# A change to a kernel

A Trainium2 kernel in raw Bass. Each change is traced through the code before it is run; then its result is given, and at the end why.

## The inputs

From the reference program:

~~~python
kernel_name = 'mk_seq_postln_d1_jaxref_r4_e3fa3f'
~~~

The reference program's inputs, by name, type and shape:

~~~text
L0_attn_x: float32 [4, 1024, 256]
L0_attn_w_wave: float32 [256, 24]
L0_attn_b_wave: float32 [24]
L0_attn_w_query: float32 [256, 128]
L0_attn_b_query: float32 [128]
L0_attn_key_weight: float32 [16]
L0_attn_w_se1: float32 [256, 64]
L0_attn_b_se1: float32 [64]
L0_attn_w_se2: float32 [64, 256]
L0_attn_b_se2: float32 [256]
L0_attn_w_out: float32 [256, 256]
L0_ffn_ln1_w: float32 [256]
L0_ffn_ln1_b: float32 [256]
L0_ffn_w_qkv: float32 [256, 768]
L0_ffn_w_proj: float32 [256, 256]
L0_ffn_ln2_w: float32 [256]
L0_ffn_ln2_b: float32 [256]
L0_ffn_gate_w: float32 [256, 8]
L0_ffn_gate_b: float32 [8]
L0_ffn_w1: float32 [8, 256, 1024]
L0_ffn_w2: float32 [8, 1024, 256]
~~~

## The kernel

This version passes the check below. Parts that the changes do not touch are left out, as marked.

~~~python
import concourse.bass as bass
from concourse import mybir
from contextlib import ExitStack
F32 = mybir.dt.float32
BF16 = mybir.dt.bfloat16
I32 = mybir.dt.int32
U16 = mybir.dt.uint16
ALU = mybir.AluOpType
ACT = mybir.ActivationFunctionType
AX = mybir.AxisListType
P = 128
B, L, C = 4, 1024, 256
TOKENS = B * L
TILES = TOKENS // P
BT = L // P
KC = C // P
# ... lines 17 to 19 left out
NW = 3 * WH + WH * POS
SE = C // 4
H, DK = 16, 16
E, HID = 8, 1024
MT = TILES + E - 1
REGION = TOKENS + P
ROW = 2 * C + 4
EPS = 1e-5
class Chain:
    def __init__(self, eng, sem, base=0):
        self.eng, self.sem, self.base, self.n = eng, sem, base, 0
# ... lines 31 to 34 left out
    def wait(self, n=None):
        self.eng.wait_ge(self.sem, self.base + (self.n if n is None else n))
# ... lines 37 to 39 left out
def build(nc, io, dr):
    with ExitStack() as top:
        sems = {}
        def sem(name):
            assert name not in sems
            sems[name] = top.enter_context(nc.semaphore(name))
            return sems[name]
        def sb(ctx, name, shape, dt=F32):
            return ctx.enter_context(nc.sbuf_tensor(name, shape, dt))
        def ps(ctx, name, shape, dt=F32):
            return ctx.enter_context(nc.psum_tensor(name, shape, dt))
# ... lines 51 to 58 stand in the diff
            par["lpos"] = sb(wave, "par_lpos", [P, TILES])
            par["alpha"] = sb(wave, "par_alpha", [P, TILES, WH])
# ... lines 61 to 69 stand in the diff
        w_in = sem("experts_in")
# ... lines 71 to 79 stand in the diff
        with ExitStack() as ctx:
            project_and_route(nc, sem, lambda *a: sb(ctx, *a), lambda *a: ps(ctx, *a), io, dr, ident, projs, projs_in, expert, at, first_in, first_loaded,
                              [(s, 32 * (B * H // 2 // 4)) for s in y_out], row, row_in, w1, w1_in)
        with ExitStack() as ctx:
            experts(nc, sem, lambda *a: sb(ctx, *a), lambda *a: ps(ctx, *a), io, dr, ident, w2, projs, expert, at, row, row_in, w1, w1_in)
def constants(nc, sem, ident, identb):
    zeroed, made = sem("ident_zeroed"), sem("ident_made")
    with nc.Block() as block:
        @block.gpsimd
        def _(pool):
            nc.gpsimd.memset(ident[:], 0.0).then_inc(zeroed, 1)
            pool.wait_ge(zeroed, 1)
            nc.gpsimd.affine_select(out=ident[:], in_=ident[:], compare_op=ALU.not_equal, fill=1.0, base=0,
                                    pattern=[[-1, P]], channel_multiplier=1).then_inc(made, 1)
        @block.vector
        def _(dve):
            dve.wait_ge(made, 1)
            nc.vector.tensor_copy(identb[:], ident[:])
# ... lines 98 to 106 left out
def project_waves(nc, sem, sb, ps, io, ident, kw, tanhs, qk):
# ... lines 108 to 110 left out
    bias = sb("pw_bias", [P, NW])
# ... lines 112 to 116 left out
    w_in, x_in = sem("wave_w_in"), [sem(f"wave_x_in{i}") for i in range(2)]
    turned, evac, mm = sem("wave_x_turned"), sem("wave_xT_ready"), sem("wave_projected")
    biased, silued, tanhed, qprod, qkd = (sem("wave_" + n) for n in ("biased", "silued", "tanhed", "qk_products", "qk_summed"))
# ... lines 120 to 124 left out
    with nc.Block() as block:
        @block.sync
        def _(sp):
            for b in range(B):
                if b >= 2:
                    sp.wait_ge(turned, b - 1)
                sp.dma_start(xb[b % 2][:], x[b]).then_inc(x_in[b % 2], 16)
        @block.scalar
        def _(a):
# ... lines 134 to 158 left out
        def _(pe):
# ... lines 160 to 182 left out
        def _(dve):
# ... lines 184 to 208 left out
def wave_normalisers(nc, sem, sb, par, tanhs, qk, dr):
    NK = REACH + 1
    mean = sb("wn_sum", [P, TILES, 3])
    steps = sb("wn_steps", [P, STEPS])
    ks = sb("wn_ks", [P, NK])
# ... lines 214 to 235 left out
    with nc.Block() as block:
        @block.gpsimd
        def _(pool):
            nc.gpsimd.iota(lpos[:], pattern=[[0, B], [P, BT]], base=0, channel_multiplier=1,
                           allow_small_or_imprecise_dtypes=True).then_inc(consts, 1)
            nc.gpsimd.iota(steps[:], pattern=[[1, STEPS]], base=-REACH, channel_multiplier=0,
                           allow_small_or_imprecise_dtypes=True).then_inc(consts, 1)
            nc.gpsimd.iota(ks[:], pattern=[[1, NK]], base=0, channel_multiplier=0,
                           allow_small_or_imprecise_dtypes=True).then_inc(consts, 1)
            nc.gpsimd.iota(far[:], pattern=[[-1, NK]], base=1000, channel_multiplier=0,
                           allow_small_or_imprecise_dtypes=True).then_inc(consts, 1)
        @block.vector
        def _(dve):
# ... lines 249 to 294 left out
        def _(a):
            a.wait_ge(asked, 1)
            nc.scalar.activation(big[:], big2[:], ACT.Exp).then_inc(acted, 1)
            nc.scalar.activation(env[:], tk[:], ACT.Exp, scale=-1.0).then_inc(acted, 1)
            a.wait_ge(asked, 2)
            nc.scalar.activation(m2[:], lnD[:], ACT.Ln).then_inc(acted, 1)
def wave_sampling(nc, sem, sb, ps, io, dr, ident, identb, par, later, later_in):
    MAGIC = 1.5 * 2.0 ** 23
    NEAR, EDGE = 2, 16
# ... lines 304 to 322 left out
    RING = 3
# ... lines 324 to 332 left out
    with ExitStack() as ctx:
# ... lines 334 to 345 left out
        rows = sb(ctx, "ws_rows", [P, L + 2 * EDGE])
        ot = [sb(ctx, f"ws_ot{i}", [P, G * P]) for i in range(2)]
        pA = [ps(ctx, f"ws_pA{i}", [P, 8 * P]) for i in range(RING)]
# ... lines 349 to 353 left out
        ready, full, free, mm, acc_out = (sem("ws_" + n) for n in ("exp", "chunk_full", "chunk_free", "products", "acc_out"))
        ot_out = [sem(f"ws_ot_out{i}") for i in range(2)]
        x = io["L0_attn_x"].rearrange("b (t p) c -> b p t c", p=P)
        outT = dr["outT"].rearrange("(q p) n -> q p n", p=P)
# ... lines 358 to 363 left out
        with nc.Block() as block, nc.allow_non_contiguous_dma(reason="per-channel vectors"):
# ... lines 365 to 424 left out
            def _(a):
                a.sem_inc(ready, READY0)
                a.sem_inc(acc_out, OUT0)
                def locate(n, g, r):
                    t = slice(n * G + r, n * G + r + 1)
                    a.wait_ge(rounded, n * G + r + 1)
                    nc.scalar.activation(raw[r % 2][:, 0:width[g][r]], mrows(g, r), ACT.Identity,
                                         bias=par["mid"][:, t], scale=par["invf"][:, t]).then_inc(raw_ready, 1)
                def place(n, g, r):
                    w, t = width[g][r], slice(n * G + r, n * G + r + 1)
                    a.wait_ge(rounded, ROUNDED0 + n * G + r + 1)
                    nc.scalar.activation(pos[r % 2][:, 0:w], step[r % 2][:, 0:w], ACT.Identity,
                                         bias=par["lpos"][:, t], scale=par["freq"][:, t]).then_inc(placed, 1)
                def exps(n, g, h):
# ... lines 439 to 441 left out
                    for r in range(G):
# ... lines 443 to 445 left out
                        nc.scalar.activation(A[:, h % QUAD, cols(g, r)], KB[g][:, cols(g, r)], ACT.Exp,
                                             bias=par["beta"][:, t, h], scale=par["alpha"][:, t, h]).then_inc(ready, 1)
# ... lines 448 to 479 left out
            def _(dve):
# ... lines 481 to 548 left out
            def _(pe):
# ... lines 550 to 604 left out
                def unit(n, g, first, last):
                    for q in range(UCH):
                        turn(n, g, q // NCH - 1 if q >= NCH else None, q % NCH)
                        if q in AT1 and not first:
# ... lines 609 to 613 left out
                unit(0, 0, True, False)
                for i in range(B - 1):
                    unit(i * 2 + 1, 1, False, False)
                    unit(i * 2 + 2, 0, False, False)
# ... lines 618 to 623 stand in the diff
    ln_w, ln_b = sb("gp_lnw", [P, KC]), sb("gp_lnb", [P, KC])
    loads = [(wse1[:], io["L0_attn_w_se1"].rearrange("(k p) n -> p k n", p=P)),
             (wse2[0:SE], io["L0_attn_w_se2"].rearrange("s (k p) -> s k p", p=P)),
             (wse2[SE:], io["L0_attn_w_se2"].rearrange("s (k p) -> s k p", p=P)),
             (wout[:], io["L0_attn_w_out"].rearrange("(k p) n -> p k n", p=P)),
             (wqkv[:], io["L0_ffn_w_qkv"].rearrange("(k p) n -> p k n", p=P)),
             (bse1[0:SE], io["L0_attn_b_se1"].rearrange("(s o) -> s o", o=1)),
             (bse1[SE:], io["L0_attn_b_se1"].rearrange("(s o) -> s o", o=1)),
             (bse2[:], io["L0_attn_b_se2"].rearrange("(k p) -> p k", p=P)),
# ... lines 633 to 639 stand in the diff
    EXCITES = 2 * KC
    CHUNKS = TOKENS // N
    PARTS = 6
    wse1, wse2, wout, wqkv, bse1, bse2, ln_w, ln_b = weights
    hb2 = sb("gp_hb2", [P, KC])
    oT, xc = sb("gp_oT", [P, 2, KC, N]), sb("gp_x", [P, T, C])
    s1, th, gated = sb("gp_s1", [P, HALF]), sb("gp_th", [P, KC, N]), sb("gp_gated", [P, KC, N])
    so, res, y0, n1 = sb("gp_so", [P, T, C]), sb("gp_res", [P, T, C]), sb("gp_y0", [P, T, C]), sb("gp_n1", [P, T, C])
    st, mv = sb("gp_st", [P, T, 6]), sb("gp_mv", [P, T, 2])
    eps, power = sb("gp_eps", [P, T]), sb("gp_power", [P, T])
    seen = sb("gp_seen", [P, 1])
    ve, rs, vn, rs2 = (sb("gp_" + n, [P, T]) for n in ("ve", "rs", "vn", "rs2"))
    zT = sb("gp_zT", [P, KC, N])
# ... lines 653 to 659 stand in the diff
    added, stats, aggred, inv, y0d, n1d, turned, zd = (sem("gp_" + n) for n in ("added", "stats", "aggr", "rstd", "y0", "n1", "turned", "z"))
    part, hi, left, midd, lo, vd = (sem("gp_" + n) for n in ("part", "hi", "rest", "mid", "lo", "v"))
    y_out, v_out, waited = sem("gp_y_out"), sem("gp_v_out"), sem("gp_waited")
    s_out = [sem(f"gp_split_out{i}") for i in range(4)]
    INV = 6
    oT_d = dr["outT"].rearrange("(k p) n -> p k n", p=P)
    x_d = io["L0_attn_x"].rearrange("b l c -> (b l) c")
    WAITS = 16 * (len(weights) + 2)
    def tokens(d, i):
        return d[bass.ds(i * N, N), :].rearrange("(t p) c -> p t c", p=P)
    def ahead(eng, chunk):
        chunk(0, None, True)
        chunk(1, 0, True)
        for i in range(2, CHUNKS - 1):
            chunk(i, i - 1, True)
        chunk(CHUNKS - 1, CHUNKS - 2, False)
    with nc.Block() as block, nc.allow_non_contiguous_dma(reason="per-channel vectors"):
        @block.sync
        def _(sp):
            def load_sums(i):
                if i >= 2:
                    sp.wait_ge(se1, i)
                sp.dma_start(oT[:, bass.ds(i % 2, 1), :, :].rearrange("p o k n -> p (o k) n"), oT_d[:, :, bass.ds(i * N, N)]).then_inc(o_in, 16)
# ... lines 683 to 685 left out
            def store_split(c, q):
                sp.wait_ge(lo, c * 4 + q + 1)
                dst = dr["qs"] if q < 2 else dr["ks"]
                sp.dma_start(dst.rearrange("s (k p) n -> k p s n", p=P)[q % 2, :, :, bass.ds(c * N, N)],
                             split[q][:]).then_inc(s_out[q], 16)
# ... lines 691 to 699 stand in the diff
                if i + 2 < CHUNKS:
                    load_sums(i + 2)
                sp.wait_ge(y0d, i * T + T)
                sp.dma_start(tokens(dr["y0"], i), y0[:]).then_inc(y_out, 16)
                if prev is not None:
# ... lines 705 to 708 left out
            sp.wait_ge(se1, 1)
            load_sums(1)
            chunk(0, None)
# ... lines 712 to 717 stand in the diff
            sp.wait_ge(y_out, 16 * CHUNKS)
            sp.wait_ge(v_out, 16 * CHUNKS)
            for q in range(4):
                sp.wait_ge(s_out[q], 16 * CHUNKS)
        @block.scalar
        def _(a):
            a.wait_ge(half, 1)
            def gate_in(i):
# ... lines 726 to 738 stand in the diff
                nc.scalar.activation(so[:], pO[:], ACT.Silu, scale=0.5).then_inc(silu3, 1)
            def z(i):
                a.wait_ge(turned, i + 1)
                for k in range(KC):
                    nc.scalar.activation(zT[:, k, :], pA[:, k, :], ACT.Identity, bias=ln_b[:, k:k + 1],
                                         scale=ln_w[:, k:k + 1]).then_inc(zd, 1)
            def top(c, q):
                a.wait_ge(part, c * PARTS + q + 1)
                a.wait_ge(s_out[q], c * 16)
                a.activation(split[q][:, 0, :], pQ[q % 3][:], ACT.Copy, scale=DK ** -0.5 if q < 2 else 1.0).then_inc(hi, 1)
                a.wait_ge(left, c * 4 + q + 1)
                a.activation(split[q][:, 1, :], rest[q][:], ACT.Copy).then_inc(midd, 1)
            def values(c, q):
                a.wait_ge(part, c * PARTS + q + 1)
                a.wait_ge(v_out, c * 16)
# ... lines 754 to 779 left out
        def _(dve):
            v = nc.vector
            dve.wait_ge(w_in, WAITS)
            v.tensor_scalar(hb2[:], bse2[:], 0.5, None, ALU.mult).then_inc(half, 1)
            def remain(c, q):
# ... lines 785 to 787 left out
                v.scalar_tensor_tensor(out=rest[q][:], in0=pQ[q % 3][:], scalar=DK ** -0.5 if q < 2 else 1.0,
                                       in1=split[q][:, 0, :], op0=ALU.mult, op1=ALU.subtract).then_inc(left, 1)
            def low(c, q):
                dve.wait_ge(midd, c * 4 + q + 1)
                v.tensor_tensor(split[q][:, 2, :], rest[q][:], split[q][:, 1, :], ALU.subtract).then_inc(lo, 1)
            def gate_sums(i):
                dve.wait_ge(tanhed, i * KC + KC)
                if i:
                    dve.wait_ge(outed, i)
# ... lines 797 to 803 stand in the diff
                dve.wait_ge(added, i + 1)
                for t in range(T):
                    v.bn_stats(st[:, t, :], res[:, t, :]).then_inc(stats, 1)
                dve.wait_ge(stats, i * T + T)
# ... lines 808 to 815 stand in the diff
                    dve.wait_ge(y_out, i * 16)
# ... lines 817 to 822 stand in the diff
                    v.tensor_scalar(n1[:, t, :], y0[:, t, :], rs2[:, t:t + 1], None, ALU.mult).then_inc(n1d, 1)
                if prev is not None:
# ... lines 825 to 843 stand in the diff
            g.memset(eps[:], EPS).then_inc(ones, 1)
# ... lines 845 to 850 stand in the diff
                pool.wait_ge(n1d, i * T)
                c.link(g.tensor_tensor(ve[:], mv[:, :, 1], eps[:], ALU.add))
                c.link(g.tensor_tensor(rs[:], ve[:], power[:], ALU.pow))
                c.link(g.tensor_tensor(vn[:], mv[:, :, 1], rs[:], ALU.mult))
                c.link(g.tensor_tensor(ve[:], vn[:], rs[:], ALU.mult))
                c.link(g.tensor_tensor(vn[:], ve[:], eps[:], ALU.add))
                c.link(g.tensor_tensor(rs2[:], vn[:], power[:], ALU.pow))
            for i in range(CHUNKS):
                chunk(i)
        @block.tensor
        def _(pe):
            pe.wait_ge(w_in, WAITS)
            def parts(c, q):
                pe.wait_ge(zd, c * KC + KC)
# ... lines 865 to 873 left out
                else:
                    for t in range(2):
                        for k in range(KC):
                            tile = 2 * (q - 4) + t
                            last = nc.tensor.matmul(pQ[q % 3][:, t * C:(t + 1) * C], zT[:, k, tile * P:(tile + 1) * P],
                                                    wqkv[:, k, 2 * C:3 * C], start=(k == 0), stop=(k == KC - 1))
                last.then_inc(part, 1)
            def squeeze(i):
# ... lines 882 to 922 stand in the diff
                        last = nc.tensor.transpose(pA[:, k, t * P:(t + 1) * P], n1[:, t, k * P:(k + 1) * P], ident[:])
                last.then_inc(turned, 1)
# ... lines 925 to 965 stand in the diff
            return k % BANKS if k < 4 * BT // BANKS * BANKS else k - 4 * BT // BANKS * BANKS
        def since(w, k):
            for back in range(1, 2 * BANKS):
                if bank((k - back) % (4 * BT)) == bank(k):
                    return None if isinstance(w, int) and w * 4 * BT + k < back else w * (4 * BT) + k - back + 1
        def beside(w, u, s):
            ahead, m = (1, (BT - TURN + s) * PER) if s < TURN else (2, (s - TURN) * PER)
# ... lines 973 to 980 stand in the diff
            for u in range(RING):
                unit(u, 0, u)
            with eng.Fori(1, UNITS // RING - 1) as i:
# ... lines 984 to 988 left out
        def _(sp):
# ... lines 990 to 992 left out
            def load(i, u):
                b, pair = place(i, u)
                def part(d, n):
                    return d[n, bass.ds(pair * (2 * DK), 2 * DK), bass.ds(b * L, L)].rearrange("(h d) n -> d h n", d=DK)
                for n, (pq, pk) in enumerate(STACK):
                    rows = slice(n * DK, (n + 1) * DK)
                    sp.dma_start(qst[u][rows, :, :], part(dr["qs"], pq)).then_inc(ld[u], 16)
                    sp.dma_start(kst[u][rows, :, :], part(dr["ks"], pk)).then_inc(ld[u], 16)
                sp.dma_start(vst[u][:].rearrange("p t h d -> p t (h d)"),
                             dr["v"][bass.ds(b * L, L), bass.ds(pair * (4 * DK), 4 * DK)].rearrange("(t p) n -> p t n", p=P)).then_inc(v_in[u], 16)
            def store_top(w, u):
                sp.wait_ge(split, w * TOPS + TOPS)
                for n in range(3):
                    sp.dma_start(qst[u][ROWS + n:ROWS + n + 1, :, :].rearrange("o h (t n) -> o (h t) n", t=BT),
                                 top3[u % 2][:, n, :]).then_inc(rows_in, 16)
            def store_y(w, i, u):
                b, pair = place(i, u - 1)
                sp.wait_ge(yd, w + 1)
                y = dr["Y"][bass.ds(b * L, L), bass.ds(pair * (2 * DK), 4 * DK)].rearrange("(x t p) c -> x p t c", x=2, p=P)
                src = yn[u // 2][:].rearrange("p (t x) q c -> p t x (q c)", x=2)
                for x in range(2):
                    sp.dma_start(y[x], src[:, :, x, :]).then_inc(y_out[u // 2], 16)
            def unit(w, i, u):
                first, left = isinstance(w, int) and w == 0, not isinstance(w, int) or w + 3 < UNITS
                if left and not first:
                    sp.wait_ge(pv, PV0 + w * BT)
                    load(i if u == 0 else i + 1, (u + 3) % RING)
                if u % 2:
                    q, hc = u // 2, HID // P // 2
                    sp.dma_start(w2[:, q * hc:(q + 1) * hc, bass.ds(i, 1), :],
                                 io["L0_ffn_w2"][bass.ds(i, 1), q * hc * P:(q + 1) * hc * P, :].rearrange("e (t p) n -> p t e n", p=P)).then_inc(w_in, 16)
                elif not first:
# ... lines 1025 to 1034 stand in the diff
            units(sp, unit)
            per_batch = H // 2 // RING
            for n in range(2):
                sp.wait_ge(y_out[n], 32 * per_batch)
            chunk = slice(0, first_in[0].shape[1] * P)
            sp.dma_start(first_in[0][:], dr["Y"][chunk, :].rearrange("(t p) c -> p t c", p=P)).then_inc(first_loaded[0], 16)
            sp.dma_start(first_in[1][:], dr["y0"][chunk, :].rearrange("(t p) c -> p t c", p=P)).then_inc(first_loaded[1][0], 16)
            store_y(UNITS - 1, UNITS // RING - 1, RING - 1)
            for n in range(2):
# ... lines 1044 to 1053 stand in the diff
                a.wait_ge(pv, PV0 + (w + 1) * BT)
                a.wait_ge(oT, w)
                a.copy(oe[:], pacc[:]).then_inc(oed, 1)
            def unit(w, i, u):
                for s in range(BT):
                    for k in range(4 * s, 4 * s + 4):
                        a.wait_ge(scored, w * (4 * BT) + k + 1)
                        a.wait_ge(pv, w * BT + s + 1)
                        a.activation(pt[k // 2 % 4][:, k % 2, :], pst[bank(k)][:], ACT.Exp).then_inc(exped, 1)
                    if s == 0 and not (isinstance(w, int) and w == 0):
                        out(w - 1)
            units(a, unit)
            out(UNITS - 1)
        @block.vector
        def _(dve):
            v = nc.vector
            def maximum(w, u, m):
                dve.wait_ge(mxmm, w * MAXIMA + m + 1)
                v.reduce_max(mx[u % 2][:, m // 2, m % 2:m % 2 + 1], pmx[bank(m)][:], AX.X).then_inc(red, 1)
            def tops(w, u):
                dve.wait_ge(red, (w + 1) * MAXIMA)
                v.tensor_tensor(top_[:], mx[u % 2][:, :, 0], mx[u % 2][:, :, 1], ALU.max).then_inc(topped, 1)
            def split_tops(w, u, link):
                t = top3[u % 2]
                if link == 0:
                    dve.wait_ge(topT, w + 1)
                    ins = (v.tensor_scalar(t[:, 0, :], negT, -1.0, None, ALU.mult))
                elif link == 1:
                    dve.wait_ge(split, w * TOPS + link)
                    ins = (v.scalar_tensor_tensor(out=tail[:], in0=negT, scalar=-1.0, in1=t[:, 0, :], op0=ALU.mult, op1=ALU.subtract))
                elif link == 2:
                    dve.wait_ge(split, w * TOPS + link)
                    ins = (v.tensor_copy(t[:, 1, :], tail[:]))
                else:
                    dve.wait_ge(split, w * TOPS + link)
                    ins = (v.tensor_tensor(t[:, 2, :], tail[:], t[:, 1, :], ALU.subtract))
                ins.then_inc(split, 1)
# ... lines 1091 to 1093 left out
            def normalise(w, i, u):
# ... lines 1095 to 1097 left out
                v.tensor_tensor(yn[u // 2][:, :, u % 2, :].rearrange("p t (h d) -> p t h d", h=2), pm[:, :, :, 0:DK],
                                rden[:].unsqueeze(3).to_broadcast([P, 8, 2, DK]), ALU.mult).then_inc(yd, 1)
            def unit(w, i, u):
                first = isinstance(w, int) and w == 0
                for s in range(BT):
                    ms = beside(w, u, s)
                    for n in range(PER):
                        if ms:
                            maximum(*ms[n])
                        if s == 2 and not first:
# ... lines 1108 to 1110 left out
                                normalise(w - 1, i if u else i - 1, (u - 1) % RING)
                        if turns(w):
                            if s == TURN - 1 and n == PER - 1:
                                tops(w + 1, u + 1)
# ... lines 1115 to 1126 stand in the diff
        @block.tensor
        def _(pe):
            def maximum(w, u, m):
                h, nt, kh = m // (2 * BT), m // 2 % BT, m % 2
                if m == 0:
                    pe.wait_ge(ld[u], (w // RING + 1) * LOADS)
                if since(w, m) is not None:
                    pe.wait_ge(red, since(w, m))
                nc.tensor.matmul(pmx[bank(m)][:], qst[u][0:ROWS, h, nt * P:(nt + 1) * P],
                                 kst[u][0:ROWS, h, kh * HALF:(kh + 1) * HALF], start=True, stop=True).then_inc(mxmm, 1)
            def turn_tops(w):
                pe.wait_ge(topped, w + 1)
                nc.tensor.transpose(negT, top_[:], ident[:]).then_inc(topT, 1)
            def turn_out(w):
                pe.wait_ge(oed, w + 1)
# ... lines 1142 to 1161 left out
            def unit(w, i, u):
                first = isinstance(w, int) and w == 0
                pe.wait_ge(rows_in, (w + 1) * 48)
                pe.wait_ge(v_in[u], (i + 1) * 16)
                for s in range(BT):
                    ms = beside(w, u, s)
                    k, n = 4 * s, 0
                    for what in ORDER:
# ... lines 1170 to 1172 left out
                        elif what == "M":
                            if ms:
                                maximum(*ms[n])
                            n += 1
                        elif what == "V":
                            if s:
                                values(w, u, s - 1)
                            elif not first:
                                values(w - 1, (u - 1) % RING, BT - 1)
                            if s == 2 and not first:
                                if turns(w - 1):
                                    pe.wait_ge(split, (w + 1) * TOPS)
                                turn_out(w - 1)
                            if s == TURN and turns(w):
                                if not first:
# ... lines 1188 to 1197 stand in the diff
            pe.wait_ge(yd, UNITS - 1)
            turn_out(UNITS - 1)
def projection_weights(sb, io):
    wp, gw, gb = sb("pg_wproj", [P, KC, C]), sb("pg_gw", [P, KC, E]), sb("pg_gb", [P, E])
# ... lines 1202 to 1208 left out
def project_and_route(nc, sem, sb, ps, io, dr, ident, weights, w_in, expert, at, first_in, first_loaded, y_out, first_rows, rows_in, w1, w1_in):
    SIZES = [4] * (TILES // 4 - 1) + [2, 2]
    FIRST = [sum(SIZES[:i]) for i in range(len(SIZES) + 1)]
    CHUNKS = len(SIZES)
    T = max(SIZES)
    N = T * P
# ... lines 1215 to 1219 left out
    RING = 4
    rows = [sb(f"pg_rows{i}", [P, T, ROW]) for i in range(RING)]
    logits = sb("pg_logits", [P, T, E])
    top1, eq, m8, first = sb("pg_max", [P, T]), sb("pg_eq", [P, T, E]), sb("pg_m8", [P, T, E]), sb("pg_first", [P, T])
    hot, lower, ones = sb("pg_hot", [P, T, E], BF16), sb("pg_lower", [P, P], BF16), sb("pg_ones", [P, P], BF16)
# ... lines 1225 to 1229 left out
    below, earlier = sb("pg_below", [1, E, E]), sb("pg_earlier", [1, E, E])
# ... lines 1231 to 1233 left out
    st, mv, seen = sb("pg_st", [P, T, 6]), sb("pg_mv", [P, T, 2]), sb("pg_seen", [P, 1])
    eps, root, rs, shift = sb("pg_eps", [P, 1]), *(sb("pg_" + n, [P, T]) for n in ("root", "rs", "shift"))
    pY, pO, pN, pG = ps("pg_pY", [P, KC, N]), ps("pg_pO", [P, T, C]), ps("pg_pN", [P, KC, N]), ps("pg_pG", [P, T, E])
# ... lines 1237 to 1244 left out
    turned, yTd, outed, added, stats, waited, aggred, rooted, inv, n2d, nT, zd, gated = (sem("pg_" + n) for n in (
# ... lines 1246 to 1255 left out
    with nc.Block() as block, nc.allow_non_contiguous_dma(reason="per-channel vectors"):
        @block.sync
        def _(sp):
# ... lines 1259 to 1282 left out
        def _(pool):
# ... lines 1284 to 1328 left out
        def _(a):
# ... lines 1330 to 1335 left out
            def scale(i):
# ... lines 1337 to 1339 left out
                for k in range(KC):
                    a.activation(zT[:, k, 0:SIZES[i] * P], pN[:, k, 0:SIZES[i] * P], ACT.Identity, bias=ln_b[:, k:k + 1],
                                 scale=ln_w[:, k:k + 1]).then_inc(zd, 1)
# ... lines 1343 to 1348 left out
            def normalise(i):
# ... lines 1350 to 1353 left out
                for t in range(SIZES[i]):
                    a.activation(rows[i % RING][:, t, 0:C], x2[i % 2][:, t, :], ACT.Identity, bias=shift[:, t:t + 1],
                                 scale=rs[:, t:t + 1]).then_inc(n2d, 1)
# ... lines 1357 to 1371 left out
        def _(dve):
# ... lines 1373 to 1529 left out
def experts(nc, sem, sb, ps, io, dr, ident, w2, weights, expert, at, row, row_in, w1, w1_in):
    HC = HID // P
    ln_w, ln_b = weights[3:5]
    ROWS, WBUFS, OUTS = len(row), len(w1), 4
    xo = [sb(f"ex_out{i}", [P, C]) for i in range(OUTS)]
    x, st, mv, seen = sb("ex_x", [P, C]), sb("ex_st", [P, 6]), sb("ex_mv", [P, 2]), sb("ex_seen", [P, 1])
# ... lines 1536 to 1539 left out
    turned, zd, up, gelu, down, added = (sem("ex_" + n) for n in ("turned", "zT", "up", "gelu", "down", "added"))
# ... lines 1541 to 1586 left out
        def _(a):
            def norm(j):
                a.wait_ge(turned, j + 1)
                if j:
                    a.wait_ge(up, j)
                for k in range(KC):
                    a.activation(zT[:, k, :], pZ[:, k, :], ACT.Identity, bias=ln_b[:, k:k + 1], scale=ln_w[:, k:k + 1]).then_inc(zd, 1)
            norm(0)
            for j in range(MT):
                a.wait_ge(up, j + 1)
                if j >= 2:
                    a.wait_ge(down, j - 1)
                a.activation(hT[j % 2][:], pH[:], ACT.Gelu_apprx_tanh).then_inc(gelu, 1)
                if j + 1 < MT:
                    norm(j + 1)
        @block.vector
        def _(dve):
            v = nc.vector
            for j in range(MT):
                dve.wait_ge(down, j + 1)
                if j:
                    dve.wait_ge(outd, j)
                v.tensor_tensor(x[:], pY[:], row[j % ROWS][:, C:2 * C], ALU.add).then_inc(added, 1)
                dve.wait_ge(added, j + 1)
                v.bn_stats(st[:], x[:]).then_inc(stats, 1)
                dve.wait_ge(stats, j + 1)
                v.tensor_copy(seen[:], st[:, 0:1]).then_inc(waited, 1)
                v.bn_aggr(mv[:], st[:]).then_inc(aggred, 1)
                dve.wait_ge(inv, j * 2 + 2)
                if j >= OUTS:
                    n = j - OUTS
                    dve.wait_ge(sent[n % 2], n // 2 * 16 + 16)
                v.tensor_scalar(xo[j % OUTS][:], x[:], mv[:, 0:1], rs[:], ALU.subtract, ALU.mult).then_inc(outd, 1)
# ... lines 1620 to 1654 left out
SCRATCH = {
# ... lines 1656 to 1672 left out
    arrays, io = {}, {}
# ... lines 1674 to 1676 left out
        io[name] = nc.dram_tensor(f"in_{name}", list(a.shape), mybir.dt.from_np(a.dtype), kind="ExternalInput").ap()
    io["out"] = nc.dram_tensor("out_0", [B, L, C], F32, kind="ExternalOutput").ap()
    dr = {n: nc.dram_tensor(f"scratch_{n}", shape, dt, kind="Internal").ap() for n, (shape, dt) in SCRATCH.items()}
# ... lines 1680 to 1682 left out
~~~

## The check

Each version is built for the chip and then run in the instruction-level simulator with its race detector on. The run must end, and the outputs must be finite and agree with the reference within bounds. A version can fail by a data race, a semaphore race, a deadlock, NaN or inf, wrong values, a read of memory that it has not written, or a refusal by the build. The simulator fills memory that was never written with NaN and refuses most reads of bytes that still belong to an earlier tile. The race detector takes semaphore waits and drains, with what follows from them, as order. Queue order serves between TensorE's matmuls and transposes, except in the row-tile case below; on another engine it does not order a compute instruction's write after an earlier compute instruction's read, whatever the distance. It also counts as data races, when nothing orders them, two engines on one PSUM bank and 32-partition quadrant, reads included; two matmuls from different row tiles of one tiling mode into one bank and quadrant; and two Pool instructions in which different Q7 cores both read or both write the same 16 partitions, the cores being counted from each operand's start partition. A wait on an engine's compute instruction covers its earlier compute instructions. Most reads of SBUF or PSUM bytes last written under another tensor's name are refused, padding included.

## Change 1, to the kernel above

~~~diff
--- before.py
+++ after.py
@@ -51,8 +51,7 @@
         ident = sb(top, "ident", [P, P])
         identb = sb(top, "identb", [P, P], BF16)
         constants(nc, sem, ident, identb)
-        early = top.enter_context(ExitStack())
-        gates, gate_loads = gate_weights(lambda *a: sb(early, *a), io)
+        gates, gate_loads = gate_weights(lambda *a: sb(top, *a), io)
         gates_in = sem("gate_weights_in")
         with ExitStack() as wave:
             par = {n: sb(wave, "par_" + n, [P, TILES]) for n in ("freq", "phase", "invf", "mid", "kmin", "kmax")}
@@ -61,9 +60,6 @@
             par["beta"] = sb(wave, "par_beta", [P, TILES, WH])
             wave_parameters(nc, sem, sb, ps, io, dr, ident, par)
             wave_sampling(nc, sem, sb, ps, io, dr, ident, identb, par, gate_loads, gates_in)
-        with ExitStack() as ctx:
-            gate_and_project(nc, sem, lambda *a: sb(ctx, *a), lambda *a: ps(ctx, *a), io, dr, ident, gates, gates_in)
-        early.close()
         projs, proj_loads = projection_weights(lambda *a: sb(top, *a), io)
         projs_in = sem("projection_weights_in")
         w2 = sb(top, "w2", [P, HID // P, E, C])
@@ -71,9 +67,13 @@
         first_in = sb(top, "first_y", [P, 4, C]), sb(top, "first_y0", [P, 4, C])
         first_loaded = sem("pg_y_in"), [sem(f"pg_y0_in{i}") for i in range(2)]
         yn, y_out = [sb(top, f"at_yn{i}", [P, 8, 2, 2 * DK]) for i in range(2)], [sem(f"at_y_out{i}") for i in range(2)]
-        with ExitStack() as ctx:
-            attention(nc, sem, lambda *a: sb(ctx, *a), lambda *a: ps(ctx, *a), io, dr, ident, w2, w_in, proj_loads, projs_in,
-                      first_in, first_loaded, yn, y_out)
+        with ExitStack() as both:
+            att = attention_buffers(sem, lambda *a: sb(both, *a))
+            with ExitStack() as ctx:
+                gate_and_project(nc, sem, lambda *a: sb(ctx, *a), lambda *a: ps(ctx, *a), io, dr, ident, gates, gates_in, att)
+            with ExitStack() as ctx:
+                attention(nc, sem, lambda *a: sb(ctx, *a), lambda *a: ps(ctx, *a), io, dr, ident, w2, w_in, proj_loads, projs_in,
+                          first_in, first_loaded, yn, y_out, att)
         expert, at = sb(top, "expert", [1, MT], I32), sb(top, "tile_row", [1, MT], I32)
         row, row_in = [sb(top, f"ex_row{i}", [P, ROW]) for i in range(8)], [sem(f"ex_row_in{i}") for i in range(8)]
         w1, w1_in = [sb(top, f"ex_w1{i}", [P, KC, HID]) for i in range(3)], [sem(f"ex_w1_in{i}") for i in range(3)]
@@ -618,6 +618,31 @@
                 unit(2 * B - 1, 1, False, True)
                 for i in range(NJ):
                     products(2 * B - 1, 1, 1, i)
+class Scores:
+    STACK = [(0, 0), (0, 1), (1, 0), (1, 1), (0, 2), (2, 0)]
+    ROWS = DK * len(STACK)
+    FULL = ROWS + 3
+    RING = 4
+    PIECES = 2 * BT
+    MAXIMA = 2 * PIECES
+    TOPS = 4
+    TURN = 5
+    PER = MAXIMA // BT
+    EARLY = (BT - TURN) * PER
+    LOADS = 2 * len(STACK) * 16
+def attention_buffers(sem, sb):
+    a = Scores()
+    a.qst = [sb(f"at_q{i}", [a.FULL, 2, L], BF16) for i in range(a.RING)]
+    a.kst = [sb(f"at_k{i}", [a.FULL, 2, L], BF16) for i in range(a.RING)]
+    a.vst = [sb(f"at_v{i}", [P, BT, 2, 2 * DK]) for i in range(a.RING)]
+    a.mx, a.top_ = [sb(f"at_mx{i}", [P, a.PIECES, 2]) for i in range(2)], sb("at_top", [P, a.PIECES])
+    a.tail = sb("at_tail", [a.PIECES, P])
+    a.top3 = [sb(f"at_top3{i}", [a.PIECES, 3, P], BF16) for i in range(2)]
+    a.ld = [sem(f"at_load{i}") for i in range(a.RING)]
+    a.v_in = [sem(f"at_v_in{i}") for i in range(a.RING)]
+    a.one_rows, a.red, a.mxmm, a.topped, a.topT, a.split, a.rows_in = (sem("at_" + n) for n in (
+        "ones", "reduced", "maxima", "top", "topT", "top_split", "top_rows"))
+    return a
 def gate_weights(sb, io):
     wse1, wse2, wout = sb("gp_wse1", [P, KC, SE]), sb("gp_wse2", [2 * SE, KC, P]), sb("gp_wout", [P, KC, C])
     wqkv, bse1, bse2 = sb("gp_wqkv", [P, KC, 3 * C]), sb("gp_bse1", [2 * SE, 1]), sb("gp_bse2", [P, KC])
@@ -633,7 +658,7 @@
              (ln_w[:], io["L0_ffn_ln1_w"].rearrange("(k p) -> p k", p=P)),
              (ln_b[:], io["L0_ffn_ln1_b"].rearrange("(k p) -> p k", p=P))]
     return (wse1, wse2, wout, wqkv, bse1, bse2, ln_w, ln_b), loads
-def gate_and_project(nc, sem, sb, ps, io, dr, ident, weights, w_in):
+def gate_and_project(nc, sem, sb, ps, io, dr, ident, weights, w_in, att):
     T = 4
     N = T * P
     HALF = N // 2
@@ -653,7 +678,11 @@
     rest = [sb(f"gp_rest{i}", [P, N]) for i in range(4)]
     split = [sb(f"gp_split{i}", [P, 3, N], BF16) for i in range(4)]
     vb = sb("gp_v", [P, T, H, 2 * DK])
-    p1, pA, pO = ps("gp_p1", [P, HALF]), ps("gp_pA", [P, KC, N]), ps("gp_pO", [P, T, C])
+    pA, pO, pM = ps("gp_pA", [P, KC, N]), ps("gp_pO", [P, T, C]), ps("gp_pM", [P, N])
+    p1, pE = pA[:, 0, 0:HALF], pO[:].rearrange("p (h k) c -> p h k c", k=KC)
+    negT = pM[0:att.PIECES, 0:P]
+    AHEAD = 3
+    FIRST = CHUNKS - att.MAXIMA // 8
     pQ = [ps(f"gp_pQ{i}", [P, N]) for i in range(3)]
     o_in, x_in, ones, half = (sem("gp_" + n) for n in ("o_in", "x_in", "consts", "half_bias"))
     se1, silu1, se2, tanhed, gate, outed, silu3 = (sem("gp_" + n) for n in ("se1", "silu1", "se2", "tanh", "gated", "wout", "silu3"))
@@ -691,9 +720,24 @@
             def store_v(c):
                 sp.wait_ge(vd, c * 2 + 2)
                 sp.dma_start(tokens(dr["v"], c), vb[:].rearrange("p t h d -> p t (h d)")).then_inc(v_out, 16)
+            def load_scores(u):
+                done = L // N * 16
+                for q in range(4):
+                    sp.wait_ge(s_out[q], done)
+                sp.wait_ge(v_out, done)
+                def part(d, n):
+                    return d[n, u * (2 * DK):(u + 1) * (2 * DK), 0:L].rearrange("(h d) n -> d h n", d=DK)
+                for n, (pq, pk) in enumerate(att.STACK):
+                    rows = slice(n * DK, (n + 1) * DK)
+                    sp.dma_start(att.qst[u][rows, :, :], part(dr["qs"], pq)).then_inc(att.ld[u], 16)
+                    sp.dma_start(att.kst[u][rows, :, :], part(dr["ks"], pk)).then_inc(att.ld[u], 16)
+                sp.dma_start(att.vst[u][:].rearrange("p t h d -> p t (h d)"),
+                             dr["v"][0:L, u * (4 * DK):(u + 1) * (4 * DK)].rearrange("(t p) n -> p t n", p=P)).then_inc(att.v_in[u], 16)
             def chunk(i, prev):
                 if i + 1 < CHUNKS:
                     load_x(i + 1)
+                if FIRST - 1 <= i < FIRST - 1 + AHEAD:
+                    load_scores(i - (FIRST - 1))
                 if prev is not None:
                     for q in range(3):
                         store_split(prev, q)
@@ -712,6 +756,10 @@
             chunk(1, 0)
             for i in range(2, CHUNKS):
                 chunk(i, i - 1)
+            sp.wait_ge(att.split, att.TOPS)
+            for n in range(3):
+                sp.dma_start(att.qst[0][att.ROWS + n:att.ROWS + n + 1, :, :].rearrange("o h (t n) -> o (h t) n", t=BT),
+                             att.top3[0][:, n, :]).then_inc(att.rows_in, 16)
             for q in range(4):
                 store_split(CHUNKS - 1, q)
             store_v(CHUNKS - 1)
@@ -726,13 +774,13 @@
                 a.wait_ge(se1, i + 1)
                 if i:
                     a.wait_ge(se2, i * EXCITES)
-                nc.scalar.activation(s1[:], p1[:], ACT.Silu, bias=bse1[:, 0:1]).then_inc(silu1, 1)
+                nc.scalar.activation(s1[:], p1, ACT.Silu, bias=bse1[:, 0:1]).then_inc(silu1, 1)
             def gate_out(i):
                 if i:
                     a.wait_ge(gate, i)
                 for k in range(KC):
                     a.wait_ge(se2, i * EXCITES + EXCITES)
-                    nc.scalar.activation(th[:, k, :].rearrange("p (h n) -> p h n", h=2), pA[:, :, k * HALF:(k + 1) * HALF], ACT.Tanh, bias=hb2[:, k:k + 1], scale=0.5).then_inc(tanhed, 1)
+                    nc.scalar.activation(th[:, k, :].rearrange("p (h n) -> p h n", h=2), pE[:, :, k, :], ACT.Tanh, bias=hb2[:, k:k + 1], scale=0.5).then_inc(tanhed, 1)
             def output(i):
                 a.wait_ge(outed, i + 1)
                 a.wait_ge(added, i)
@@ -797,7 +845,26 @@
                 v.scalar_tensor_tensor(out=gated[:], in0=th[:], scalar=1.0,
                                        in1=oT[:, bass.ds(i % 2, 1), :, :].rearrange("p o k n -> p (o k) n"), op0=ALU.add,
                                        op1=ALU.mult).then_inc(gate, 1)
+            def peak(n):
+                w, m = n // att.MAXIMA, n % att.MAXIMA
+                dve.wait_ge(att.mxmm, n + 1)
+                v.reduce_max(att.mx[w][:, m // 2, m % 2:m % 2 + 1], pM[:], AX.X).then_inc(att.red, 1)
+            def peaks(i, first, last):
+                if i >= FIRST:
+                    for n in range(first, last):
+                        peak((i - FIRST) * 8 + n)
+            def split_tops():
+                t = att.top3[0]
+                dve.wait_ge(att.topT, 1)
+                v.tensor_scalar(t[:, 0, :], negT, -1.0, None, ALU.mult).then_inc(att.split, 1)
+                dve.wait_ge(att.split, 1)
+                v.scalar_tensor_tensor(out=att.tail[:], in0=negT, scalar=-1.0, in1=t[:, 0, :], op0=ALU.mult, op1=ALU.subtract).then_inc(att.split, 1)
+                dve.wait_ge(att.split, 2)
+                v.tensor_copy(t[:, 1, :], att.tail[:]).then_inc(att.split, 1)
+                dve.wait_ge(att.split, 3)
+                v.tensor_tensor(t[:, 2, :], att.tail[:], t[:, 1, :], ALU.subtract).then_inc(att.split, 1)
             def chunk(i, prev, more):
+                peaks(i, 0, 2)
                 dve.wait_ge(silu3, i + 1)
                 dve.wait_ge(x_in, i * 16 + 16)
                 v.tensor_tensor(res[:], so[:], xc[:], ALU.add).then_inc(added, 1)
@@ -808,8 +875,11 @@
                 v.tensor_copy(seen[:], st[:, T - 1, 0:1]).then_inc(waited, 1)
                 for t in range(T):
                     v.bn_aggr(mv[:, t, :], st[:, t, :]).then_inc(aggred, 1)
+                peaks(i, 2, 3)
                 if prev is not None:
                     remain(prev, 0)
+                peaks(i, 3, 4)
+                if prev is not None:
                     remain(prev, 1)
                 dve.wait_ge(inv, i * INV + 2)
                 if i:
@@ -817,6 +887,7 @@
                 for t in range(T):
                     v.tensor_scalar(y0[:, t, :], res[:, t, :], mv[:, t, 0:1], rs[:, t:t + 1],
                                     ALU.subtract, ALU.mult).then_inc(y0d, 1)
+                peaks(i, 4, 5)
                 dve.wait_ge(inv, i * INV + INV)
                 for t in range(T):
                     dve.wait_ge(y0d, i * T + t + 1)
@@ -825,19 +896,29 @@
                     low(prev, 0)
                     low(prev, 1)
                     remain(prev, 2)
+                peaks(i, 5, 6)
                 if more:
                     gate_sums(i + 1)
+                peaks(i, 6, 7)
                 if prev is not None:
                     remain(prev, 3)
                     low(prev, 2)
                     low(prev, 3)
+                peaks(i, 7, 8)
             gate_sums(0)
             ahead(dve, chunk)
+            dve.wait_ge(att.red, att.MAXIMA)
+            v.tensor_tensor(att.top_[:], att.mx[0][:, :, 0], att.mx[0][:, :, 1], ALU.max).then_inc(att.topped, 1)
+            split_tops()
             for q in range(4):
                 remain(CHUNKS - 1, q)
                 if q:
                     low(CHUNKS - 1, q - 1)
+                for n in range(2):
+                    peak(att.MAXIMA + 2 * q + n)
             low(CHUNKS - 1, 3)
+            for n in range(8, att.EARLY):
+                peak(att.MAXIMA + n)
         @block.gpsimd
         def _(pool):
             g = nc.gpsimd
@@ -845,6 +926,9 @@
             g.memset(power[:], -0.5).then_inc(ones, 1)
             g.memset(vb[:, :, :, DK:2 * DK], 1.0).then_inc(ones, 1)
             pool.wait_ge(ones, 3)
+            for k in att.kst:
+                g.memset(k[att.ROWS:att.FULL, :, :], 1.0).then_inc(att.one_rows, 1)
+            pool.wait_ge(att.one_rows, att.RING)
             def chunk(i):
                 c = Chain(pool, inv, i * INV)
                 pool.wait_ge(aggred, i * T + T)
@@ -882,41 +966,64 @@
                 pe.wait_ge(o_in, i * 16 + 16)
                 if i:
                     pe.wait_ge(silu1, i)
+                if i >= 2:
+                    pe.wait_ge(zd, (i - 1) * KC)
                 for k in range(KC):
                     for h in range(2):
-                        last = nc.tensor.matmul(p1[h * SE:(h + 1) * SE, :], wse1[:, k, :],
+                        last = nc.tensor.matmul(pA[h * SE:(h + 1) * SE, 0, 0:HALF], wse1[:, k, :],
                                                 oT[:, bass.ds(i % 2, 1), k, h * HALF:(h + 1) * HALF], start=(k == 0), stop=(k == KC - 1))
                 last.then_inc(se1, 1)
             def excite(i):
                 pe.wait_ge(silu1, i + 1)
-                if i >= 2:
-                    pe.wait_ge(zd, (i - 1) * KC)
+                if i:
+                    pe.wait_ge(silu3, i)
                 for k in range(KC):
                     for h in range(2):
-                        nc.tensor.matmul(pA[:, h, k * HALF:(k + 1) * HALF], wse2[h * SE:(h + 1) * SE, k, :],
+                        nc.tensor.matmul(pE[:, h, k, :], wse2[h * SE:(h + 1) * SE, k, :],
                                          s1[h * SE:(h + 1) * SE, :], start=True, stop=True).then_inc(se2, 1)
+            def peak(n):
+                w, m = n // att.MAXIMA, n % att.MAXIMA
+                h, nt, kh = m // (2 * BT), m // 2 % BT, m % 2
+                if m == 0:
+                    pe.wait_ge(att.ld[w], att.LOADS)
+                if w:
+                    pe.wait_ge(att.split, 2)
+                if n:
+                    pe.wait_ge(att.red, n)
+                nc.tensor.matmul(pM[:], att.qst[w][0:att.ROWS, h, nt * P:(nt + 1) * P],
+                                 att.kst[w][0:att.ROWS, h, kh * N:(kh + 1) * N], start=True, stop=True).then_inc(att.mxmm, 1)
+            def peaks(i, n):
+                if i >= FIRST:
+                    peak((i - FIRST) * 8 + n)
             def chunk(i, prev, more):
                 pe.wait_ge(gate, i + 1)
                 if prev is not None:
                     pe.wait_ge(silu3, i)
                 for t in range(T):
+                    if t == T // 2:
+                        peaks(i, 0)
                     for k in range(KC):
                         last = nc.tensor.matmul(pO[:, t, :], gated[:, k, t * P:(t + 1) * P], wout[:, k, :],
                                                 start=(k == 0), stop=(k == KC - 1))
                 last.then_inc(outed, 1)
+                peaks(i, 1)
                 if prev is not None:
                     parts(prev, 0)
+                peaks(i, 2)
                 if more:
                     squeeze(i + 1)
                 if prev is not None:
                     parts(prev, 1)
+                    peaks(i, 3)
                     parts(prev, 2)
+                peaks(i, 4)
                 if more:
                     excite(i + 1)
                 if prev is not None:
                     for q in range(3, PARTS):
                         parts(prev, q)
-                pe.wait_ge(tanhed, (i + 2) * KC if more else (i + 1) * KC)
+                        peaks(i, q + 2)
+                pe.wait_ge(silu1, i + 2 if more else i + 1)
                 for t in range(T):
                     pe.wait_ge(n1d, i * T + t + 1)
                     for k in range(KC):
@@ -925,41 +1032,32 @@
             squeeze(0)
             excite(0)
             ahead(pe, chunk)
+            pe.wait_ge(att.topped, 1)
+            pe.wait_ge(att.red, att.MAXIMA)
+            nc.tensor.transpose(negT, att.top_[:], ident[:]).then_inc(att.topT, 1)
             for q in range(PARTS):
                 parts(CHUNKS - 1, q)
-def attention(nc, sem, sb, ps, io, dr, ident, w2, w_in, later, later_in, first_in, first_loaded, yn, y_out):
+                for n in range(2):
+                    peak(att.MAXIMA + 2 * q + n)
+def attention(nc, sem, sb, ps, io, dr, ident, w2, w_in, later, later_in, first_in, first_loaded, yn, y_out, att):
     UNITS = B * H // 2
-    STACK = [(0, 0), (0, 1), (1, 0), (1, 1), (0, 2), (2, 0)]
-    ROWS = DK * len(STACK)
-    FULL = ROWS + 3
+    STACK, ROWS, FULL, RING, LOADS = att.STACK, att.ROWS, att.FULL, att.RING, att.LOADS
+    PIECES, MAXIMA, TOPS, TURN, PER = att.PIECES, att.MAXIMA, att.TOPS, att.TURN, att.PER
     HALF = L // 2
-    PIECES = 2 * BT
-    MAXIMA = 2 * PIECES
-    RING = 4
     PV0 = 2
     BANKS = 3
-    LOADS = 2 * len(STACK) * 16
-    TOPS = 4
-    PER = MAXIMA // BT
     ORDER = "SSMSMVMSM"
-    TURN = 5
-    qst = [sb(f"at_q{i}", [FULL, 2, L], BF16) for i in range(RING)]
-    kst = [sb(f"at_k{i}", [FULL, 2, L], BF16) for i in range(RING)]
-    vst = [sb(f"at_v{i}", [P, BT, 2, 2 * DK]) for i in range(RING)]
+    qst, kst, vst, mx, top_, tail, top3 = att.qst, att.kst, att.vst, att.mx, att.top_, att.tail, att.top3
+    ld, v_in, one_rows, red, mxmm = att.ld, att.v_in, att.one_rows, att.red, att.mxmm
+    topped, topT, split, rows_in = att.topped, att.topT, att.split, att.rows_in
     pt = [sb(f"at_p{i}", [P, 2, HALF]) for i in range(4)]
-    mx, top_ = [sb(f"at_mx{i}", [P, PIECES, 2]) for i in range(2)], sb("at_top", [P, PIECES])
-    tail = sb("at_tail", [PIECES, P])
-    top3 = [sb(f"at_top3{i}", [PIECES, 3, P], BF16) for i in range(2)]
     oe = sb("at_oe", [P, HALF])
     rden = sb("at_rden", [P, 8, 2])
     pst = [ps(f"at_pst{i}", [P, HALF]) for i in range(BANKS)]
     pmx = [ps(f"at_pmx{i}", [P, HALF]) for i in range(BANKS)]
     pacc, pm = ps("at_pacc", [P, HALF]), ps("at_pm", [P, 8, 2, 2 * DK])
-    one_rows = sem("at_ones")
-    ld = [sem(f"at_load{i}") for i in range(RING)]
-    v_in = [sem(f"at_v_in{i}") for i in range(RING)]
-    scored, exped, pv, red, mxmm = (sem("at_" + n) for n in ("scored", "exp", "pv", "reduced", "maxima"))
-    topped, topT, split, rows_in, oed, oT, yd, rd = (sem("at_" + n) for n in ("top", "topT", "top_split", "top_rows", "acc_out", "outT", "y", "rden"))
+    scored, exped, pv = (sem("at_" + n) for n in ("scored", "exp", "pv"))
+    oed, oT, yd, rd = (sem("at_" + n) for n in ("acc_out", "outT", "y", "rden"))
     negT = pm[0:PIECES, 0:2, :, :].rearrange("p t h d -> p (t h d)")
     with nc.Block() as block, nc.allow_non_contiguous_dma(reason="per-channel vectors"):
         def bank(k):
@@ -973,8 +1071,6 @@
             if isinstance(w, int) and w + ahead >= UNITS:
                 return []
             return [(w + ahead, (u + ahead) % RING, m + n) for n in range(PER)]
-        def early():
-            return [(0, 0, m) for m in range(MAXIMA)] + [(1, 1, m) for m in range((BT - TURN) * PER)]
         def turns(w):
             return not isinstance(w, int) or w + 1 < UNITS
         def units(eng, unit):
@@ -1025,10 +1121,6 @@
                     store_y(w - 1, i if u else i - 1, (u - 1) % RING)
                 if turns(w):
                     store_top(w + 1, (u + 1) % RING)
-            for u in range(3):
-                load(0, u)
-            store_top(0, 0)
-            sp.wait_ge(mxmm, 1)
             load(0, 3)
             for dst, src in later:
                 sp.dma_start(dst, src).then_inc(later_in, 16)
@@ -1044,10 +1136,6 @@
                 sp.wait_ge(y_out[n], 32 * per_batch * (B - 1))
             sp.wait_ge(w_in, 16 * 2 * E)
             sp.wait_ge(later_in, 16 * len(later))
-        @block.gpsimd
-        def _(pool):
-            for k in kst:
-                nc.gpsimd.memset(k[ROWS:FULL, :, :], 1.0).then_inc(one_rows, 1)
         @block.scalar
         def _(a):
             def out(w):
@@ -1115,12 +1203,6 @@
                             link = (s - TURN) * PER + n - 1
                             if 0 <= link < TOPS:
                                 split_tops(w + 1, u + 1, link)
-            for e in early():
-                maximum(*e)
-                if e[0] == 0 and e[2] == MAXIMA - 1:
-                    tops(0, 0)
-                if e[0] == 1 and e[2] < TOPS:
-                    split_tops(0, 0, e[2])
             units(dve, unit)
             invert(UNITS - 1)
             normalise(UNITS - 1, UNITS // RING - 1, RING - 1)
@@ -1188,10 +1270,6 @@
                                     pe.wait_ge(yd, w)
                                 turn_tops(w + 1)
             pe.sem_inc(pv, PV0)
-            for e in early():
-                maximum(*e)
-                if e[0] == 0 and e[2] == MAXIMA - 1:
-                    turn_tops(0)
             pe.wait_ge(one_rows, RING)
             units(pe, unit)
             values(UNITS - 1, RING - 1, BT - 1)
~~~

### Trace

1. Hunks in order.
   - `build`: gate weights move to `top`. `attention_buffers` lives in `both`, around `gate_and_project` and `attention`.
   - New `Scores` and `attention_buffers`: qst, kst, vst, mx, top_, tail, top3 and their semaphores.
   - `gate_and_project` PSUM: `p1` becomes a view of pA, `pE` a view of pO, and pM is a new bank.
   - SP: `load_scores` in three chunks, and the top rows stored at the end.
   - ACT: reads `p1` and `pE`.
   - DVE: `peak`, `peaks`, `split_tops`.
   - Pool: kst ones rows.
   - PE: new waits in `squeeze` and `excite`, peaks, one transpose, 12 tail peaks.
   - `attention`: loads 0 to 2, the early maxima, the ones memset and `store_top(0)` are removed.

2. Counts. CHUNKS = 8, PIECES = 16, MAXIMA = 32, PER = 4, EARLY = 3*4 = 12, FIRST = 8 - 4 = 4. Chunks 4 to 7 give 8 peaks each, so n = 0..31. On PE the tail gives 6*2 = 12. On DVE it gives 4*2 and then 8..11, so 12. Both engines stop at 44.

3. PSUM space: pA 2 banks, pO 2, pM 1, pQ 3, so 8 of 8.

4. SBUF while gate and attention buffers coexist. att: 8*4096 + 4*2048 + 256 + 64 + 512 + 1536 = 43,328 B. gp: about 71,000 B. w2 65,536, first_in 8,192, yn 4,096, gates 9,756, idents 768, projection weights about 2,200. The sum is about 204,900 B against about 212,992, so it fits. The gates (9.8 KB) now also persist into `project_and_route`, whose buffers are partly left out; that total cannot be formed.

5. Does sharing pA break squeeze, silu1, transpose and z? `squeeze(i+1)` runs in chunk i. For i = 1 it is squeeze(2), with `pe.wait_ge(zd, (i - 1) * KC)` = 2, so z(0) has read pA. `silu1 >= 2` frees p1. Transposes of chunk 1 wait `silu1, i + 2` = 3, so p1 of squeeze(2) has been read. Last chunk, i = 7, has no squeeze; there `parts(6, ..)` waits zd >= 14, which covers z(6), and silu1 >= 8 holds. Ordered throughout.

6. pO shared between excite and output. `excite(i+1)` waits `silu3 >= i+1`, so output(i) has read pO. The out matmuls of chunk i+1 wait `gate >= i+2`; that gate waited on `tanhed`, the ACT reads of pE. View: `(h k)` maps h to bank h and k to a 256-column half. The two row tiles, `s1[h * SE:...]`, therefore write different banks, which avoids the row-tile collision the Trainium skill describes for one bank. Tanh reads `pE[:, :, k, :]` as (h, n), matching `th`. In squeeze the two h groups lie in different quadrants, and `first_mm` clears per bank and quadrant, so neither clears the other.

7. Are the early loads ordered after their DRAM stores? `load_scores(0)` runs in SP chunk 3 before `store_split(2, q)`, and waits s_out[q] and v_out >= 1024/512*16 = 32. Only chunks 0 and 1 have been issued then, provided q = 3 and v are stored in the left-out tail of `chunk`; so 32 means both have landed in full. Columns 0:1024 are exactly these chunks. Later stores touch other columns. ld[u] receives 12*16 = 192 = LOADS.

8. pM handshake. PE `peak(n)` waits `red >= n`, DVE waits `mxmm >= n + 1`. One bank, strict alternation, no overlap. The operand rows 0:96 are all written by the DMAs.

9. Can the alternation deadlock? PE order in chunk 4: out 0-1, P0, out 2-3, P1, parts 0, P2, squeeze, parts 1, P3, parts 2, P4, excite, parts 3, P5, parts 4, P6, parts 5, P7, transposes. DVE: p0, p1, res/stats/aggr, p2, remain 0, p3, remain 1, y0, p4, n1, low 0-1, remain 2, p5, gate_sums, p6, remain 3, low 2-3, p7.
   - P2 needs p1, which needs only P1.
   - P3 needs p2, hence silu3 for this chunk, issued after `outed`.
   - P4 needs p3, hence remain 0, hence part 0 and ACT `top(prev, 0)`.
   - P5 needs p4: remain 1 and inv; part 1 is already issued.
   - P6 needs p5: remain 2, with part 2 issued.
   - P7 needs p6: gate_sums(5), hence tanh from excite, issued after P4.
   - P0 of chunk 5 needs p7: low 3, with part 3 issued.

   An open point is ACT's own order, which is left out. A cycle would follow, for example, from gate_out(i+1) ahead of top(prev, 0), or ahead of output(i). DVE's use of remain 0 and 1 before y0 points to the tops coming early, but the printed lines do not show it.

10. End of the block. PE waits topped and red >= 32, then transposes into negT, rows 0:16 of pM. `split_tops` reads it under topT >= 1. P32 waits `split >= 2`, after both negT readers. SP waits split >= 4; DVE reaches that before remain(7, 0), so it needs no store of chunk 7. P33 needs p32 after remain 0; P35 needs p34 after low 0; P37 after remain 2 and low 1; P39 after remain 3; P41 after low 3. The parts precede each of these on PE.

11. Pool. Is the memset of `k[96:99]`, counted from partition 96, a Q7 conflict with full-height memsets? `pool.wait_ge(ones, 3)` precedes it and `pool.wait_ge(att.one_rows, att.RING)` follows. The four memsets use the same core. Closed by those two lines.

12. Removed waits in `attention`. rows_in: SP sends 3 DMAs = 48, and PE still waits `(w + 1) * 48`. one_rows is still awaited. load(0, 3) remains, and follows SP's waits for all s_out and v_out at 16*CHUNKS. The dropped `sp.wait_ge(mxmm, 1)` guarded no bytes. The first maximum there is (1, 12): since gives red >= 42 and 44 stand. DVE waits mxmm >= 45, the next increment. m = 15 waits red >= 45, reached. split for w = 1 counts 5..8 and topT 2. negT in `pm` is first written by turn_tops(1), then read.

13. Names: mx, top_, tail, top3, ld, v_in and the semaphores are unpacked, `early()` is gone from all its users, and `both` outlives `attention`. No stale-name read appears.

14. Weighing. No fault is found on any printed line. The riskiest new access is squeeze and transpose sharing pA with ACT, closed by `pe.wait_ge(zd, (i - 1) * KC)` and `pe.wait_ge(silu1, i + 2 if more else i + 1)`. What remains includes ACT's unseen order (deadlock) and the unseen space in `project_and_route`. The forecast is that the version passes.

Verdict before the run: it passes the check (chance of passing: 82 in 100).

### Result

The version passed the check. It also gave the right result on a Trainium2 chip.

## Why change 1 passed

A near version failed with a data race:

~~~text
RaceCondition: Serialization hazard (Pool instruction with Q7 core 6 writing SBUF partitions 96-111 then Pool instruction with Q7 core 0 writing SBUF partitions 96-111): the earlier instruction is Pool instruction #117 and engine Pool is only synchronized with Pool instructions through #114 when the current instruction issues; two Q7 cores both reading, or both writing, the same 16 SBUF partitions at the same time can corrupt data and hang the Pool engine (seen on trn2 hardware). Make the Pool engine wait for the earlier instruction's completion before it issues the current one.
Earlier instruction:
[cut]
~~~

From that version to this one:

~~~diff
--- before.py
+++ after.py
@@ -926,7 +926,8 @@
             g.memset(power[:], -0.5).then_inc(ones, 1)
             g.memset(vb[:, :, :, DK:2 * DK], 1.0).then_inc(ones, 1)
+            pool.wait_ge(ones, 3)
             for k in att.kst:
                 g.memset(k[att.ROWS:att.FULL, :, :], 1.0).then_inc(att.one_rows, 1)
-            pool.wait_ge(ones, 3)
+            pool.wait_ge(att.one_rows, att.RING)
             def chunk(i):
                 c = Chain(pool, inv, i * INV)
~~~

The riskiest new access is the Pool fill `g.memset(k[att.ROWS:att.FULL, :, :], 1.0)`. It starts at partition 96, so core 0 writes there. The preceding `g.memset(vb[:, :, :, DK:2 * DK], 1.0)` starts at partition 0, so core 6 holds partitions 96-111. `pool.wait_ge(ones, 3)`, placed between them, keeps this right: all three full-height memsets have completed first.

In the near version that wait stood after the loop. Its message reports core 6 writing 96-111, then core 0, with #117 earlier and Pool synchronized only through #114. #117 is likely the `vb` memset and the later instruction the first `kst` memset.

The rule comes from the message: two Q7 cores writing the same 16 partitions need a completion wait between them. The Trainium skill agrees that consecutive Pool instructions are no barrier between cores.

`pool.wait_ge(att.one_rows, att.RING)` guards the other side, where core 0's fills precede the full-height `tensor_tensor` in `chunk`; `aggred` alone does not name those fills. That wait's absence by itself was not run.

The trace in hindsight. The forecast was right. Step 11 decided it: it counted cores from partition 96 and named both Pool waits, the first being the line whose place caused the near version's race. Recounted: 43,328 B of attention buffers, 8 PSUM banks, 32 + 12 = 44 peaks, and `red >= 42` for the first maximum left to `attention`.

Step 7 rested on the unseen store of q = 3 and v, step 9 on ACT's unseen order, step 4 on the unseen buffers of `project_and_route`. The passing run settles the deadlock and space doubts, and that these orders satisfy the checker. Step 14 ranked the shared pA as riskiest; the near version shows the Pool fills were at least as exposed.

To carry over. When a Pool instruction on a slice starting at a nonzero partition is added beside full-height Pool instructions, count the Q7 cores from each start partition. Where different cores both read or both write the same 16 partitions, check that a Pool wait that covers the earlier one, or a drain, stands between them, on both sides of the new instruction.
